# A change to a kernel

A Trainium2 kernel in Tile for eight cores. Each change is traced through the code before it is run; then its result is given, and at the end why.

## The inputs

From the reference program:

~~~python
kernel_name = 'mk_sandwich_d1_jaxref_r4_15874d'
~~~

The reference program's inputs, by name, type and shape, before any split over the cores:

~~~text
L0_attn_x: bfloat16 [4, 512, 1024]
L0_attn_w_qkv: bfloat16 [1536, 1024]
L0_attn_b_qkv: bfloat16 [1536]
L0_attn_w_o: bfloat16 [1024, 1024]
L0_attn_b_o: bfloat16 [1024]
L0_ffn_gate_w: bfloat16 [8, 1024]
L0_ffn_base_w: bfloat16 [1024, 1024]
L0_ffn_base_b: bfloat16 [1024]
L0_ffn_lora_A: bfloat16 [8, 16, 1024]
L0_ffn_lora_B: bfloat16 [8, 1024, 16]
~~~

## The kernel

This version passes the check below.

~~~python
import math
from contextlib import ExitStack
import ml_dtypes
import numpy as np
import concourse.bass as bass
import concourse.tile as tile
from concourse import mybir
from concourse.kernels.custom_comms.operand import DstId, remote_transfer
from concourse.libnrt import (
    PhysicalAddress,
    get_dma_mask_from_physical,
    logical_to_physical_core_id,
)
BF = mybir.dt.bfloat16
F32 = mybir.dt.float32
ACT = mybir.ActivationFunctionType
ALU = mybir.AluOpType
AX = mybir.AxisListType
GROUPS = [list(range(8))]
EPS = 1e-5
def input_shard_spec():
    return {
        "L0_attn_x": (("core_a", "core_b"), None, None),
        "L0_attn_w_o": (("core_a", "core_b", "hbm"), None),
        "L0_ffn_base_w": (("core_a", "core_b", "hbm"), None),
        "L0_ffn_lora_A": (("core_a", "core_b", "hbm"), None, None),
        "L0_ffn_lora_B": (None, ("core_a", "core_b", "hbm"), None),
    }
def _consts():
    p = np.arange(128)
    t = np.arange(512)
    inv = 1.0 / 10000.0 ** (np.arange(0, 32, 2, dtype=np.float32) / 32)
    ang = t[None, :].astype(np.float32) * inv[(p % 32) // 2][:, None]
    cos = np.cos(ang)
    sin = np.sin(ang) * np.where(p % 2 == 0, -1.0, 1.0)[:, None]
    perm = np.zeros((128, 128), np.float32)
    perm[p ^ 1, p] = 1.0
    ident = np.eye(128, dtype=np.float32)
    mask = np.zeros((128, 512), np.float32)
    mask[:, 384:] = np.where(p[None, :] > p[:, None], -1e30, 0.0)
    sel = np.zeros((128, 4, 128), np.float32)
    for j in range(4):
        sel[32 * j, j, :] = -1.0
    blk = (p[:, None] // 32 == np.arange(4)[None, :]).astype(np.float32)
    ones = np.ones((128, 128), np.float32)
    bc = np.zeros((128, 128), np.float32)
    bc[2:4, :] = 1.0
    parts = [ident, perm, ones, bc, cos, sin, blk, mask, sel.reshape(128, 512)]
    return np.concatenate(parts, 1).astype(ml_dtypes.bfloat16)
C_ID, C_PERM, C_ONE, C_BC, C_COS, C_SIN, C_BLK, C_END = np.cumsum(
    [0, 128, 128, 128, 128, 512, 512, 4]
).tolist()
SAFE = 63.0
def kernel(tc, ins, outs):
    nc = tc.nc
    out = outs[0]
    x = ins["L0_attn_x"]
    w_qkv, b_qkv = ins["L0_attn_w_qkv"], ins["L0_attn_b_qkv"]
    w_o, b_o = ins["L0_attn_w_o"], ins["L0_attn_b_o"]
    gate_w = ins["L0_ffn_gate_w"]
    base_w, base_b = ins["L0_ffn_base_w"], ins["L0_ffn_base_b"]
    lora_A, lora_B = ins["L0_ffn_lora_A"], ins["L0_ffn_lora_B"]
    scale = 1.0 / math.sqrt(32.0)
    of = out.rearrange("b s d -> (b s) d")
    ctab = nc.inline_tensor(_consts(), name="ctab")
    hs_sp = nc.sync.partition_id() % 2
    hs_pl = nc.gpsimd.partition_id() % 2
    with (
        tc.sbuf_pool(name="sb", bufs=1) as sb,
        tc.psum_pool(name="ps", bufs=2) as ps,
        nc.allow_low_precision("bf16 intermediates"),
        nc.allow_non_contiguous_dma("small weights"),
        ExitStack() as es,
        ExitStack() as early,
    ):
        ea = early.enter_context(tc.sbuf_pool(name="ea", bufs=1))
        wk = early.enter_context(tc.sbuf_pool(name="wk", bufs=2))
        nc.scalar.preload_act_table_set("natural_log_exp_and_others")
        xs = ea.tile([128, 4, 1024], BF, name="xs")
        ct = sb.tile([128, C_END], BF, name="ct")
        wq = ea.tile([128, 6, 1024], BF, name="wq")
        wor = ea.tile([128, 1024], BF, name="wor")
        wbs = ea.tile([128, 1024], BF, name="wbs")
        las = ea.tile([16, 1024], BF, name="las")
        lbs = ea.tile([128, 8, 16], BF, name="lbs")
        gws = ea.tile([8, 1024], BF, name="gws")
        w2 = ea.tile([2, 6, 128], BF, name="w2")
        bvb = ea.tile([128, 1], BF, name="bvb")
        brows = sb.tile([128, 2, 1024], BF, name="brows")
        xo = sb.tile([128, 2, 1024], BF, name="xo")
        def load_x(t, eng):
            eng.dma_start(out=xs[:, t, :], in_=x[0, t * 128 : (t + 1) * 128, :])
        def load_q(g):
            rows = w_qkv[bass.ds(hs_sp * 512, 512), :]
            nc.sync.dma_start(
                out=wq[:, g, :],
                in_=rows.rearrange("(j g d) i -> g j d i", j=4, g=4)[g],
            )
        epst = sb.tile([128, 1], F32, name="epst")
        warm = ea.tile([128, 512], BF, name="warm")
        nc.gpsimd.memset(warm[:], 1.0)
        nc.gpsimd.memset(epst[:], EPS)
        minus = sb.tile([128, 128], BF, name="minus")
        nc.gpsimd.memset(minus[:], -1.0)
        nc.scalar.dma_start(out=ct[:, 0:C_COS], in_=ctab[:, 0:C_COS])
        load_x(0, nc.sync)
        load_x(1, nc.scalar)
        def load_kv(i):
            nc.sync.dma_start(
                out=wq[:, 4 + i, :],
                in_=w_qkv[bass.ds(hs_sp * 128 + 1024 + 256 * i, 128), :],
            )
        load_kv(0)
        load_x(2, nc.sync)
        load_x(3, nc.scalar)
        load_q(0)
        nc.sync.dma_start(out=ct[:, C_COS:], in_=ctab[:, C_COS:C_END])
        load_kv(1)
        for g in range(1, 4):
            load_q(g)
        nc.sync.dma_start(out=wor[:], in_=w_o[:, :])
        nc.sync.dma_start(out=wbs[:], in_=base_w[:, :])
        nc.sync.dma_start(
            out=xo[:],
            in_=x[0, bass.ds(hs_sp * 256, 256), :].rearrange("(t p) d -> p t d", t=2),
        )
        nc.gpsimd.dma_start(
            out=w2[1:2, 0:4, :].rearrange("p g (j d) -> p g j d", j=4),
            in_=b_qkv[bass.ds(hs_pl * 512, 512)]
            .rearrange("(j g d) -> g j d", j=4, g=4)
            .unsqueeze(0),
        )
        nc.gpsimd.dma_start(
            out=w2[1:2, 4, :], in_=b_qkv[bass.ds(hs_pl * 128 + 1024, 128)].unsqueeze(0)
        )
        nc.gpsimd.dma_start(
            out=bvb[:], in_=b_qkv[bass.ds(hs_pl * 128 + 1280, 128)].unsqueeze(1)
        )
        nc.gpsimd.dma_start(out=las[:], in_=lora_A[0, :, :])
        nc.gpsimd.dma_start(out=gws[:], in_=gate_w[:, :])
        nc.gpsimd.dma_start(out=lbs[:], in_=lora_B[:, :, :].rearrange("e o r -> o e r"))
        for i, b in enumerate((b_o, base_b)):
            nc.gpsimd.dma_start(
                out=brows[:, i, :], in_=b[:].unsqueeze(0).to_broadcast([128, 1024])
            )
        ident = ct[:, C_ID : C_ID + 128]
        pack_o = ea.tile([128, 1024], BF, name="pack_o")
        pack_f = ea.tile([128, 1280], BF, name="pack_f")
        ag_o = sb.tile([128, 8, 1024], BF, name="ag_o")
        ag_f = sb.tile([128, 8, 1280], BF, name="ag_f")
        xa = sb.tile([128, 4, 256], BF, name="xa")
        groups = [range(a, b) for a, b in ((1, 2), (2, 3), (3, 4), (4, 6), (6, 8))]
        gath = [
            sb.tile([128, len(r), 1024], BF, name=f"gath{t}_{r[0]}")
            for t in range(2)
            for r in groups
        ]
        cc = es.enter_context(
            tc.collective(
                replica_groups=GROUPS,
                shared_outs=[ag_o[:], ag_f[:]]
                + [xa[:]]
                + [a[:] for a in gath],
                sems=13,
            )
        )
        s_ago, s_agf = cc.sems[0:2]
        s_xa, s_out = cc.sems[2], cc.sems[3:13]
        def mm(o, l, r, start=True, stop=True):
            nc.tensor.matmul(o, l, r, start=start, stop=stop, skip_group_check=True)
        def rsqrt(var, scl, name):
            rs = wk.tile([128, 2], F32, name="rs_" + name)
            nc.scalar.activation(
                out=rs[:, 0:1], in_=var, func=ACT.Ln, bias=epst[:], scale=scl
            )
            nc.scalar.activation(
                out=rs[:, 1:2], in_=rs[:, 0:1], func=ACT.Exp, scale=-0.5
            )
            return rs[:, 1:2]
        def ln_stats(halves, name):
            st = wk.tile([128, 2, 6], F32, name="st_" + name)
            for i, h in enumerate(halves):
                nc.vector.bn_stats(out=st[:, i, :], in_=h)
            mv = wk.tile([128, 2], F32, name="mv_" + name)
            nc.vector.bn_aggr(out=mv[:], in_=st[:].rearrange("p a b -> p (a b)"))
            return mv[:, 0:1], rsqrt(mv[:, 1:2], 1.0, name)
        kz = [ea.tile([128, 512], BF, name=f"kz{j}") for j in range(4)]
        wos = ea.tile([128, 2, 4, 128], BF, name="wos")
        iota = sb.tile([128, 8], F32, name="iota")
        xT = ea.tile([128, 8, 512], BF, name="xT")
        wqT = [ea.tile([128, 8, 128], BF, name=f"wqT{i}") for i in range(6)]
        vs = ea.tile([128, 4, 4, 33], BF, name="vs")
        bcol = sb.tile([128, 1], F32, name="bcol")
        qk = [ea.tile([128, 512], BF, name=f"qk{g}") for g in range(4)]
        sq = [ea.tile([128, 512], BF, name=f"sq{g}") for g in range(5)]
        cosr = ea.tile([128, 512], BF, name="cosr")
        sinr = ea.tile([128, 512], BF, name="sinr")
        mv4 = ea.tile([128, 4, 2], F32, name="mv4")
        rs4 = ea.tile([128, 4], F32, name="rs4")
        mc = ea.tile([128, 4, 4], BF, name="mc")
        msT = ea.tile([4, 512], BF, name="msT")
        kfull = ea.tile([128, 512], BF, name="kfull")
        def evac(eng, dst, src):
            if eng == "act":
                nc.scalar.copy(out=dst, in_=src)
            elif eng == "pool":
                nc.gpsimd.tensor_copy(out=dst, in_=src)
            else:
                nc.vector.tensor_copy(out=dst, in_=src)
        def turn(src, dst, eng, tag="t"):
            pt = ps.tile(
                [128, 8, 128], BF, name="pt", tag=tag, bufs=2 if tag == "t" else 1
            )
            for kt in range(8):
                nc.tensor.transpose(pt[:, kt, :], src(kt), ident)
            evac(eng, dst, pt[:])
        def turn_q(i, eng, tag="t"):
            turn(lambda kt: wq[:, i, kt * 128 : (kt + 1) * 128], wqT[i][:], eng, tag)
        def stats1(t):
            st = wk.tile([128, 2, 6], F32, name="st_ln1")
            for i in range(2):
                nc.vector.bn_stats(out=st[:, i, :], in_=xs[:, t, i * 512 : i * 512 + 512])
            nc.vector.bn_aggr(out=mv4[:, t, :], in_=st[:].rearrange("p a b -> p (a b)"))
        def columns():
            lv = wk.tile([128, 4], F32, name="lv")
            nc.scalar.activation(out=lv[:], in_=mv4[:, :, 1], func=ACT.Ln, bias=epst[:])
            nc.scalar.activation(out=rs4[:], in_=lv[:], func=ACT.Exp, scale=-0.5)
            nc.scalar.activation(out=mc[:, :, 1], in_=lv[:], func=ACT.Exp, scale=0.5)
            nc.vector.tensor_scalar(
                out=mc[:, :, 0], in0=mv4[:, :, 0], scalar1=-1.0, scalar2=None,
                op0=ALU.mult,
            )
            nc.vector.tensor_copy(out=mc[:, :, 2], in_=rs4[:])
            nc.vector.tensor_sub(out=mc[:, :, 3], in0=rs4[:], in1=mc[:, :, 2])
        def rows():
            pm = ps.tile([4, 512], BF, name="pm4", tag="t")
            for t in range(4):
                nc.tensor.transpose(pm[:, t * 128 : (t + 1) * 128], mc[:, t, :], ident)
            nc.vector.tensor_copy(out=msT[:], in_=pm[:])
            pr = ps.tile([128, 512], F32, name="prs", tag="t")
            mm(pr[:], ct[0:4, C_BC : C_BC + 128], msT[:])
            return pr
        def tables(pr):
            for dst, src in ((cosr, C_COS), (sinr, C_SIN)):
                nc.vector.tensor_mul(out=dst[:], in0=pr[:], in1=ct[:, src : src + 512])
        def row_sums(pw, i, g, first):
            for kt in range(8):
                mm(
                    pw[:, i, :], ct[:, C_ONE : C_ONE + 1], wqT[g][:, kt, :],
                    first and kt == 0, kt == 7,
                )
        def turn_x(t, eng, tag="t"):
            turn(
                lambda kt: xs[:, t, kt * 128 : (kt + 1) * 128],
                xT[:, :, t * 128 : (t + 1) * 128], eng, tag,
            )
        def proj_mm(pq, g, h, first):
            hs = slice(h * 256, (h + 1) * 256)
            for kt in range(8):
                mm(pq[:, hs], wqT[g][:, kt, :], xT[:, kt, hs], first and kt == 0, False)
        def proj_end(pq, g):
            mm(pq, w2[:, g, :], msT[0:2, :], False, True)
        def rope_in(pq, eng):
            qb = wk.tile([128, 512], BF, name="qb", bufs=3)
            evac(eng, qb[:], pq)
            return qb
        def rope_turn(qb):
            pr = ps.tile([128, 512], F32, name="pr", tag="t")
            mm(pr[:], ct[:, C_PERM : C_PERM + 128], qb[:])
            return pr
        def rope_cos(qb, eng):
            t1 = wk.tile([128, 512], BF, name="t1", bufs=3)
            eng.tensor_mul(out=t1[:], in0=qb[:], in1=cosr[:])
            return t1
        def rope_sin(pr):
            t2 = wk.tile([128, 512], BF, name="t2", bufs=3)
            nc.vector.tensor_mul(out=t2[:], in0=pr[:], in1=sinr[:])
            return t2
        def rope_sum(g, t1, t2):
            dst = qk[g] if g < 4 else kfull
            nc.vector.tensor_add(out=dst[:], in0=t1[:], in1=t2[:])
        def spread(js):
            for j in js:
                r = slice(32 * j, 32 * j + 32)
                nc.vector.tensor_copy(out=kz[j][r, :], in_=kfull[r, :])
        def square(g):
            src = qk[g] if g < 4 else kfull
            nc.gpsimd.tensor_mul(out=sq[g][:], in0=src[:], in1=src[:])
        wbc = ea.tile([128, 1024], BF, name="wbc")
        def centre():
            st = wk.tile([128, 2, 6], F32, name="st_b")
            for i in range(2):
                nc.vector.bn_stats(out=st[:, i, :], in_=wbs[:, i * 512 : (i + 1) * 512])
            mv = wk.tile([128, 2], F32, name="mv_b")
            nc.vector.bn_aggr(out=mv[:], in_=st[:].rearrange("p a b -> p (a b)"))
            nc.vector.tensor_scalar(
                out=wbc[:], in0=wbs[:], scalar1=mv[:, 0:1], scalar2=None,
                op0=ALU.subtract,
            )
        def big():
            return ps.tile([128, 2, 512], F32, name="pqb", tag="big")[:, 0, :]
        with tc.manual_schedule(
            engines={
                mybir.EngineType.PE, mybir.EngineType.Activation,
                mybir.EngineType.DVE, mybir.EngineType.Pool,
            }
        ):
            hs_pe = nc.tensor.partition_id() % 2
            def idle(n):
                wz = ps.tile([128, 512], F32, name="wz", tag="t")
                for i in range(n):
                    mm(wz[:], warm[:, 0:128], warm[:])
            idle(4)
            nc.gpsimd.memset(vs[:, :, :, 32], 1.0)
            nc.gpsimd.iota(
                iota[:], pattern=[[1, 8]], base=0, channel_multiplier=0,
                allow_small_or_imprecise_dtypes=True,
            )
            for j in range(4):
                nc.gpsimd.memset(kz[j][:], 0.0)
            for t in range(4):
                stats1(t)
            turn_x(0, "act")
            turn_x(1, "act")
            turn_q(4, "act", "o0")
            turn_x(2, "act")
            turn_x(3, "act", "o1")
            pqk, pq0 = big(), big()
            proj_mm(pqk, 4, 0, True)
            turn_q(0, "act")
            pwk = ps.tile([1, 2, 128], F32, name="pwk", tag="o0", bufs=1)
            row_sums(pwk, 0, 4, True)
            proj_mm(pqk, 4, 1, False)
            columns()
            nc.scalar.copy(out=w2[0:1, 4, :], in_=pwk[:, 0, :])
            prs = rows()
            proj_end(pqk, 4)
            tables(prs)
            qbk = rope_in(pqk, "act")
            pwq = ps.tile([1, 4, 128], F32, name="pwq", tag="o1", bufs=1)
            row_sums(pwq, 0, 0, True)
            nc.scalar.copy(out=w2[0:1, 0, :], in_=pwq[:, 0, :])
            proj_mm(pq0, 0, 0, True)
            t1k = rope_cos(qbk, nc.gpsimd)
            prk = rope_turn(qbk)
            t2k = rope_sin(prk)
            proj_mm(pq0, 0, 1, False)
            proj_end(pq0, 0)
            qb0 = rope_in(pq0, "act")
            t1q = rope_cos(qb0, nc.vector)
            prq = rope_turn(qb0)
            rope_sum(4, t1k, t2k)
            spread((0, 1))
            t2q = rope_sin(prq)
            rope_sum(0, t1q, t2q)
            spread((2, 3))
            turn_q(5, "act")
            row_sums(pwk, 1, 5, False)
            nc.scalar.copy(out=w2[0:1, 5, :], in_=pwk[:, 1, :])
            nc.gpsimd.tensor_copy(out=bcol[:], in_=bvb[:])
            square(4)
            square(0)
            for g in range(1, 4):
                turn_q(g, "act")
                row_sums(pwq, g, g, False)
            nc.scalar.copy(out=w2[0:1, 1:4, :], in_=pwq[:, 1:4, :])
            centre()
        def project(g, n):
            pq = ps.tile([128, 512], F32, name="pq", tag="t")
            for kt in range(8):
                mm(pq[:], wqT[g][:, kt, :], xT[:, kt, :], kt == 0, False)
                if kt % n == n - 1 and kt < 7:
                    yield
            proj_end(pq[:], g)
            qb = rope_in(pq[:], "dve")
            t1 = rope_cos(qb, nc.vector)
            yield
            yield
            rope_sum(g, t1, rope_sin(rope_turn(qb)))
            square(g)
        def packs():
            for a in range(2):
                nc.gpsimd.tensor_copy(
                    out=wos[:, a, :, :].rearrange("p g (j d) -> p g j d", j=4),
                    in_=wor[:, a * 512 : (a + 1) * 512].rearrange(
                        "p (j g d) -> p g j d", j=4, g=4
                    ),
                )
            turn(
                lambda i: wos[:, i // 4, i % 4, :],
                pack_o[:].rearrange("p (a b) -> p a b", a=8), "dve",
            )
            cc.remote_dma_broadcast_einops(
                ag_o[:], pack_o[:], remote_sem=s_ago, repeat="R p f -> S p R f"
            )
            yield
            turn(
                lambda kt: wbc[:, kt * 128 : (kt + 1) * 128],
                pack_f[:, 0:1024].rearrange("p (a b) -> p a b", a=8), "dve",
            )
            yield
            pt = ps.tile([128, 8, 128], BF, name="pt", tag="t")
            for kt in range(8):
                nc.tensor.transpose(
                    pt[:, 0, kt * 16 : (kt + 1) * 16],
                    las[:, kt * 128 : (kt + 1) * 128], ident[0:16, 0:16],
                )
                nc.tensor.transpose(
                    pt[:, 2, kt * 8 : (kt + 1) * 8],
                    gws[:, kt * 128 : (kt + 1) * 128], ident[0:8, 0:8],
                )
            nc.tensor.transpose(pt[:, 1, :], lbs[:].rearrange("p e r -> p (e r)"), ident)
            nc.vector.tensor_copy(
                out=pack_f[:, 1024:1280], in_=pt[:, 0:2, :].rearrange("p a b -> p (a b)")
            )
            nc.vector.tensor_copy(
                out=gT[:].rearrange("p a b -> p (a b)"), in_=pt[:, 2, 0:64]
            )
            cc.remote_dma_broadcast_einops(
                ag_f[:], pack_f[:], remote_sem=s_agf, repeat="R p f -> S p R f"
            )
            cc.wait_inc(s_ago, 16, acquire=[ag_o[:]])
            cc.wait_inc(s_agf, 16, acquire=[ag_f[:]])
        gT = sb.tile([128, 8, 8], BF, name="gT")
        aT = ea.tile([128, 2, 4, 256], BF, name="aT")
        def row_max(q, mT, mpad, cs):
            m32 = wk.tile([128, 4, 4], F32, name="m32", bufs=1)
            for qt in range(4):
                w = (qt + 1) * 128
                for j in range(4):
                    s = ps.tile([128, 512], F32, name="s", tag="t")
                    mm(s[:, 0:w], q[:, qt * 128 : w], kz[j][:, 0:w])
                    junk = wk.tile([128, 512], BF, name="junk", bufs=1)
                    nc.vector.tensor_tensor_reduce(
                        out=junk[:, 0:w], in0=s[:, 0:w], in1=cs[:, 512 - w : 512],
                        scale=1.0, scalar=-3e38, op0=ALU.add, op1=ALU.max,
                        accum_out=m32[:, qt, j : j + 1],
                    )
            nc.gpsimd.tensor_copy(
                out=mpad[:].rearrange("p q (j r) -> p q j r", j=4)[:, :, :, 0],
                in_=m32[:],
            )
            pm = ps.tile([128, 512], BF, name="pm", tag="t")
            for qt in range(4):
                nc.tensor.transpose(
                    pm[:, qt * 128 : (qt + 1) * 128], mpad[:, qt, :], ident
                )
            nc.vector.tensor_copy(out=mT[:], in_=pm[:])
        def scores(q, kt, jp, mT=None, cs=None):
            q0 = kt * 128
            w = 512 - q0
            pT = wk.tile([128, 2, 512], BF, name="pT", bufs=6)
            if mT is None:
                st = ps.tile([128, 2, 512], F32, name="st", tag="big")
            for jj in range(2):
                j = jp * 2 + jj
                if mT is not None:
                    s1 = ps.tile([128, 512], F32, name="s1", tag="t")
                    mm(s1[:, 0:w], kz[j][:, q0 : q0 + 128], q[:, q0:512], True, False)
                    mm(
                        s1[:, 0:w], cs[:, 512 + 128 * j : 640 + 128 * j],
                        mT[:, q0:512], False, True,
                    )
                    nc.scalar.activation(
                        out=pT[:, jj, 0:w], in_=s1[:, 0:w], func=ACT.Exp, scale=scale
                    )
                else:
                    mm(st[:, jj, 0:w], kz[j][:, q0 : q0 + 128], q[:, q0:512])
            if mT is None:
                nc.scalar.activation(
                    out=pT[:, :, 0:w], in_=st[:, :, 0:w], func=ACT.Exp, scale=scale
                )
            nc.gpsimd.affine_select(
                out=pT[:, :, 0:128], in_=pT[:, :, 0:128], pattern=[[0, 2], [1, 128]],
                compare_op=ALU.is_ge, fill=0.0, base=0, channel_multiplier=-1,
            )
            return pT
        def new_po():
            po = [ps.tile([128, 512], F32, name="po", tag=f"o{h}", bufs=1) for h in range(2)]
            return [t[:, 0:264].rearrange("p (t j e) -> p t j e", t=2, j=4) for t in po]
        def weigh(po, kt, jp, pT):
            for jj in range(2):
                j = jp * 2 + jj
                for qt in range(kt, 4):
                    mm(
                        po[qt // 2][:, qt % 2, j, 0:33],
                        pT[:, jj, (qt - kt) * 128 : (qt - kt + 1) * 128],
                        vs[:, kt, j, :],
                        kt == 0 and j == 0 and qt % 2 == 0, kt == qt,
                    )
        def normalise(po, h):
            rz = wk.tile([128, 2, 4], F32, name="rz")
            am = wk.tile([128, 2, 4, 32], BF, name="am")
            nc.vector.reciprocal(out=rz[:], in_=po[h][:, :, :, 32])
            nc.vector.tensor_mul(
                out=am[:], in0=po[h][:, :, :, 0:32],
                in1=rz[:].unsqueeze(3).to_broadcast([128, 2, 4, 32]),
            )
            return am
        def flip(dst, am):
            pa = ps.tile([128, 2, 128], BF, name="pa", tag="t")
            for i in range(2):
                nc.tensor.transpose(
                    pa[:, i, :], am[:, i, :, :].rearrange("p j d -> p (j d)"), ident
                )
            nc.vector.tensor_scalar(
                out=dst, in0=pa[:].rearrange("p a b -> p (a b)"),
                scalar1=bcol[:], scalar2=None, op0=ALU.add,
            )
        def check_norms():
            pn = ps.tile([128, 5, 4, 4], F32, name="pn", tag="t")
            for g in range(5):
                for t in range(4):
                    mm(
                        pn[:, g, t, :], sq[g][:, t * 128 : (t + 1) * 128],
                        ct[:, C_BLK : C_BLK + 4],
                    )
                yield
            n2 = sb.tile([128, 2], BF, name="n2")
            nc.vector.tensor_reduce(
                out=n2[:, 0:1], in_=pn[:, 0:4, :, :].rearrange("p a b c -> p (a b c)"),
                axis=AX.X, op=ALU.max,
            )
            nc.vector.tensor_reduce(
                out=n2[:, 1:2], in_=pn[:, 4, :, :].rearrange("p b c -> p (b c)"),
                axis=AX.X, op=ALU.max,
            )
            yield
            pn2 = ps.tile([1, 2, 128], BF, name="pn2", tag="t")
            for i in range(2):
                nc.tensor.transpose(pn2[:, i, :], n2[:, i : i + 1], ident)
            nm = sb.tile([1, 2], F32, name="nm")
            nc.vector.tensor_reduce(out=nm[:], in_=pn2[:], axis=AX.X, op=ALU.max)
            bound = sb.tile([1, 1], F32, name="bound")
            nc.vector.tensor_mul(out=bound[:], in0=nm[:, 0:1], in1=nm[:, 1:2])
            nc.vector.tensor_scalar(
                out=flag[:], in0=bound[:], scalar1=(SAFE / scale) ** 2, scalar2=None,
                op0=ALU.is_gt,
            )
        flag = sb.tile([1, 1], mybir.dt.int32, name="flag")
        def halves(tag):
            if tag == "o":
                return [
                    ps.tile([128, 512], F32, name="pbo", tag=f"o{n}", bufs=1)[:]
                    for n in range(2)
                ]
            b = ps.tile([128, 2, 512], F32, name="pbig", tag=tag)
            return [b[:, n, :] for n in range(2)]
        def wo_bias(py):
            for n in range(2):
                mm(py[n], ident, brows[:, 0, n * 512 : (n + 1) * 512], True, False)
        def wo_part(py, lhs, half, g, last):
            for n in range(2):
                mm(
                    py[n].rearrange("p (r o) -> p r o", r=4), lhs,
                    ag_o[:, 4 * n : 4 * n + 4, bass.ds((half * 4 + g) * 128, 128)],
                    False, last,
                )
        def wo_own(py, t, g):
            wo_part(
                py,
                aT[:, bass.ds(hs_pe, 1), g, t * 128 : (t + 1) * 128].rearrange(
                    "p a b -> p (a b)"
                ),
                hs_pe, g, False,
            )
        def wo_other(py, t, g):
            wo_part(py, xa[:, g, t * 128 : (t + 1) * 128], 1 - hs_pe, g, g == 3)
        steps = [(g, kt, jp) for g in range(4) for kt in range(4) for jp in range(2)]
        def chain(*gens):
            for g in gens:
                yield from g
                yield
        extra = chain(
            project(1, 4), project(2, 4), packs(), project(3, 3), check_norms()
        )
        with tc.manual_schedule(
            engines={mybir.EngineType.PE, mybir.EngineType.DVE}
        ):
            pTs, pos, flips = {}, {}, []
            def step_scores(i):
                g, kt, jp = steps[i]
                return scores(qk[g][:], kt, jp)
            for i in (0, 1):
                pTs[i] = step_scores(i)
            pv = ps.tile([128, 4, 128], F32, name="pv", tag="o0", bufs=1)
            for t in range(4):
                for kt in range(8):
                    mm(
                        pv[:, t, :], xT[:, kt, t * 128 : (t + 1) * 128],
                        wqT[5][:, kt, :], t == 0 and kt == 0, False,
                    )
                mm(
                    pv[:, t, :], msT[0:1, t * 128 : (t + 1) * 128], w2[0:1, 5, :],
                    False, True,
                )
            nc.vector.tensor_mul(
                out=vs[:, :, :, 0:32], in0=pv[:].rearrange("p t (j d) -> p t j d", j=4),
                in1=rs4[:].unsqueeze(2).unsqueeze(3).to_broadcast([128, 4, 4, 32]),
            )
            def weigh_step(i):
                g, kt, jp = steps[i]
                if g not in pos:
                    pos[g] = new_po()
                weigh(pos[g], kt, jp, pTs.pop(i))
                if jp == 1 and kt % 2:
                    flips.append((i + 3, aT[:, kt // 2, g, :], normalise(pos[g], kt // 2)))
            for i in range(len(steps)):
                if i + 2 < len(steps):
                    pTs[i + 2] = step_scores(i + 2)
                if i:
                    weigh_step(i - 1)
                next(extra, None)
                while flips and flips[0][0] <= i:
                    flip(*flips.pop(0)[1:])
            for _ in extra:
                pass
            py0 = halves("big")
            wo_bias(py0)
            weigh_step(len(steps) - 1)
            early_g = (0, 1)
            wo_own(py0, 0, 0)
            unsafe = nc.values_load(flag[:], min_val=0, max_val=1)
            for f in flips:
                flip(*f[1:])
            wo_own(py0, 0, 1)
        with tc.If(unsafe > 0):
            cs = ea.tile([128, 1024], BF, name="cs")
            nc.sync.dma_start(out=cs[:], in_=ctab[:, C_END:])
            mT = ea.tile([128, 512], BF, name="mT")
            mpad = ea.tile([128, 4, 128], BF, name="mpad")
            nc.gpsimd.memset(mpad[:], 0.0)
            qg = ea.tile([128, 512], BF, name="qg")
            ag = ea.tile([128, 2, 256], BF, name="ag")
            qa = ea.tile([128, 4, 512], BF, name="qa")
            for g in range(4):
                nc.vector.tensor_copy(out=qa[:, g, :], in_=qk[g][:])
            with tc.For_i(0, 4, 1) as g:
                nc.vector.tensor_copy(
                    out=qg[:], in_=qa[:, bass.ds(g, 1), :].rearrange("p a b -> p (a b)")
                )
                row_max(qg, mT, mpad, cs)
                po = new_po()
                for kt in range(4):
                    for jp in range(2):
                        weigh(po, kt, jp, scores(qg, kt, jp, mT, cs))
                for h in range(2):
                    flip(ag[:, h, :], normalise(po, h))
                nc.vector.tensor_copy(
                    out=aT[:, :, bass.ds(g, 1), :].rearrange("p h a b -> p h (a b)"),
                    in_=ag[:],
                )
            wo_bias(py0)
            for g in early_g:
                wo_own(py0, 0, g)
        for arm in tc.SwitchCoreId([mybir.EngineType.Pool], n=128):
            rank = arm.logical % 8
            base = arm.logical - rank
            dst = logical_to_physical_core_id(
                base + (rank ^ 1), arm.node_id_4, trn_type="TRN2"
            )
            pa = PhysicalAddress.from_phys(dst)
            free = get_dma_mask_from_physical(arm.pa.phys, dst)
            engines = [e for e in range(16) if free >> e & 1]
            cc.remote_dma_fused(
                [
                    remote_transfer(
                        dst_ids=[DstId(rid=pa.rid, pnc=pa.pnc)],
                        dma_engine_mask=sum(1 << e for e in engines[8 * i : 8 * i + 8]),
                        remote_sem=s_xa.sem,
                        src=aT[:, ~rank & 1, 2 * i : 2 * i + 2, :].rearrange(
                            "p a b -> p (a b)"
                        ),
                        dst=xa[:, 2 * i : 2 * i + 2, :].rearrange("p a b -> p (a b)"),
                    )
                    for i in range(2)
                ]
            )
        cc.wait_inc(s_xa, 16, acquire=[xa[:]])
        def store(ob, t):
            for arm in tc.SwitchCoreId(
                [mybir.EngineType.Pool, mybir.EngineType.SP], n=128
            ):
                rank = arm.logical % 8
                phys = [
                    logical_to_physical_core_id(
                        arm.logical - rank + r, arm.node_id_4, trn_type="TRN2"
                    )
                    for r in range(8)
                ]
                masks = [get_dma_mask_from_physical(p, phys[0]) for p in phys]
                if rank:
                    pa = PhysicalAddress.from_phys(phys[0])
                    i = [rank in r for r in groups].index(True)
                    cc.remote_dma_fused(
                        [
                            remote_transfer(
                                dst_ids=[DstId(rid=pa.rid, pnc=pa.pnc)],
                                dma_engine_mask=masks[rank],
                                remote_sem=s_out[len(groups) * t + i].sem,
                                src=ob[:],
                                dst=gath[len(groups) * t + i][:, rank - groups[i][0], :],
                            )
                        ]
                    )
                else:
                    nc.sync.dma_start(out=of[t * 128 : (t + 1) * 128, :], in_=ob[:])
                    for i, rs in enumerate(groups):
                        k = len(groups) * t + i
                        cc.wait_inc(
                            s_out[k],
                            sum(bin(masks[r]).count("1") for r in rs),
                            acquire=[gath[k][:]],
                        )
                        nc.sync.dma_start(
                            out=of[rs[0] * 256 : (rs[-1] + 1) * 256, :].rearrange(
                                "(r t p) d -> t p r d", t=2, p=128
                            )[t],
                            in_=gath[k][:],
                        )
        pys = [py0, None]
        c = [{}, {}]
        def rstd_of(var, bias, name):
            rs = wk.tile([128, 2], F32, name="rs_" + name)
            nc.scalar.activation(out=rs[:, 0:1], in_=var, func=ACT.Ln, bias=bias)
            nc.scalar.activation(
                out=rs[:, 1:2], in_=rs[:, 0:1], func=ACT.Exp, scale=-0.5
            )
            return rs
        def stats(parts, name):
            st = wk.tile([128, 2, 6], F32, name="st_" + name)
            for i, h in enumerate(parts):
                nc.vector.bn_stats(out=st[:, i, :], in_=h)
            mv = wk.tile([128, 2], F32, name="mv_" + name)
            nc.vector.bn_aggr(out=mv[:], in_=st[:].rearrange("p a b -> p (a b)"))
            return mv
        def stats_y(t):
            c[t]["mv1"] = stats(pys[t], "lny")
            c[t]["rs1"] = rstd_of(c[t]["mv1"][:, 1:2], epst[:], "lny")
        def residual(t):
            x1 = c[t]["x1"] = wk.tile([128, 1024], BF, name="x1")
            for n in range(2):
                ns = slice(n * 512, (n + 1) * 512)
                if t:
                    yb = wk.tile([128, 512], BF, name="yb")
                    nc.scalar.mul(out=yb[:], in_=pys[t][n], mul=c[t]["rs1"][:, 1:2])
                    nc.vector.tensor_add(out=x1[:, ns], in0=yb[:], in1=xo[:, t, ns])
                    continue
                nc.vector.scalar_tensor_tensor(
                    out=x1[:, ns], in0=pys[t][n], scalar=c[t]["rs1"][:, 1:2],
                    in1=xo[:, t, ns], op0=ALU.mult, op1=ALU.add,
                )
        def turn_x1(t, ns=(0, 1)):
            if 0 in ns:
                c[t]["x2T"] = [
                    wk.tile([128, 4, 128], BF, name=f"x2T{n}") for n in range(2)
                ]
            x2T = c[t]["x2T"]
            for n in ns:
                pt = ps.tile([128, 4, 128], BF, name="pt", tag="t")
                for i in range(4):
                    kt = 4 * n + i
                    nc.tensor.transpose(
                        pt[:, i, :], c[t]["x1"][:, kt * 128 : (kt + 1) * 128], ident
                    )
                nc.scalar.copy(out=x2T[n][:], in_=pt[:])
        def x2(t, kt):
            return c[t]["x2T"][kt // 4][:, kt % 4, :]
        def small(shape, dt, name):
            return ps.tile(shape, dt, name=name, tag="t")
        def small_mm(t):
            pl = c[t]["pl"] = small([128, 136], F32, "pl")
            for kt in range(8):
                mm(pl[:, 128:136], x2(t, kt), gT[:, kt, :], kt == 0, kt == 7)
                mm(
                    pl[:, 0:128].rearrange("p (e r) -> p e r", e=8), x2(t, kt),
                    ag_f[:, :, 1024 + kt * 16 : 1024 + kt * 16 + 16], False, kt == 7,
                )
        def stats_x(t):
            x1 = c[t]["x1"]
            mv = c[t]["mv2"] = stats([x1[:, 0:512], x1[:, 512:1024]], "ln2")
            rs = c[t]["rs2"] = rstd_of(mv[:, 1:2], epst[:], "ln2")
            sd = wk.tile([128, 1], F32, name="sd")
            nc.scalar.activation(out=sd[:], in_=rs[:, 0:1], func=ACT.Exp, scale=0.5)
            dg = c[t]["dg"] = wk.tile([128, 128], BF, name="dg")
            nc.scalar.mul(out=dg[:], in_=ident, mul=sd[:])
            e2 = c[t]["e2"] = wk.tile([128, 1], F32, name="e2")
            nc.vector.tensor_scalar(
                out=e2[:], in0=mv[:, 1:2], scalar1=EPS, scalar2=EPS,
                op0=ALU.add, op1=ALU.mult,
            )
            ps1 = c[t]["ps1"] = wk.tile([128, 1], F32, name="ps1")
            nc.vector.tensor_scalar(
                out=ps1[:], in0=c[t]["mv1"][:, 0:1], scalar1=c[t]["rs1"][:, 1:2],
                scalar2=-1.0, op0=ALU.mult, op1=ALU.mult,
            )
        def route(t):
            pc = wk.tile([128, 136], F32, name="pc")
            nc.vector.scalar_tensor_tensor(
                out=pc[:], in0=nsum[:], scalar=c[t]["mv2"][:, 0:1], in1=c[t]["pl"][:],
                op0=ALU.mult, op1=ALU.add,
            )
            lg = pc[:, 128:136]
            mx = wk.tile([128, 8], F32, name="mx")
            nc.vector.max(out=mx[:], in_=lg)
            gsc = wk.tile([128, 4], F32, name="gsc")
            nc.vector.tensor_sub(out=gsc[:, 0:1], in0=mx[:, 1:2], in1=mx[:, 0:1])
            nc.scalar.activation(
                out=gsc[:, 1:2], in_=gsc[:, 0:1], func=ACT.Exp,
                scale=c[t]["rs2"][:, 1:2],
            )
            ix = wk.tile([128, 8], mybir.dt.uint32, name="ix")
            nc.vector.max_index(out=ix[:], in_max=mx[:], in_values=lg)
            ixf = wk.tile([128, 2], F32, name="ixf")
            nc.vector.tensor_copy(out=ixf[:], in_=ix[:, 0:2])
            c[t]["route"] = pc, gsc, ixf
        def mix(t):
            pc, gsc, ixf = c[t]["route"]
            nc.vector.tensor_scalar(
                out=gsc[:, 2:3], in0=gsc[:, 1:2], scalar1=0.5, scalar2=0.5,
                op0=ALU.mult, op1=ALU.add,
            )
            wf = wk.tile([128, 2, 8], F32, name="wf")
            nc.vector.tensor_scalar(
                out=wf[:, 1, :], in0=iota[:], scalar1=ixf[:, 1:2],
                scalar2=gsc[:, 1:2], op0=ALU.is_equal, op1=ALU.mult,
            )
            nc.vector.reciprocal(out=gsc[:, 3:4], in_=gsc[:, 2:3])
            nc.vector.scalar_tensor_tensor(
                out=wf[:, 0, :], in0=iota[:], scalar=ixf[:, 0:1], in1=wf[:, 1, :],
                op0=ALU.is_equal, op1=ALU.add,
            )
            hs = c[t]["hs"] = wk.tile([128, 8, 16], BF, name="hs")
            nc.vector.scalar_tensor_tensor(
                out=hs[:], in0=pc[:, 0:128].rearrange("p (e r) -> p e r", e=8),
                scalar=gsc[:, 3:4],
                in1=wf[:, 0, :].unsqueeze(2).to_broadcast([128, 8, 16]),
                op0=ALU.mult, op1=ALU.mult,
            )
        def base_mm(t, n, kts=range(8)):
            if "pf" not in c[t]:
                c[t]["pf"] = [halves("big")[0] for n in range(2)] if t else halves("o")
            pf = c[t]["pf"]
            o3 = pf[n].rearrange("p (r o) -> p r o", r=4)
            for kt in kts:
                mm(
                    o3, x2(t, kt),
                    ag_f[:, 4 * n : 4 * n + 4, kt * 128 : (kt + 1) * 128], kt == 0, False,
                )
        def turn_h(t):
            ph = small([128, 128], BF, "ph")
            nc.tensor.transpose(ph[:], c[t]["hs"][:].rearrange("p e r -> p (e r)"), ident)
            hT = c[t]["hT"] = wk.tile([128, 128], BF, name="hT")
            nc.scalar.copy(out=hT[:], in_=ph[:])
        def bias_mm(t):
            for n in range(2):
                mm(
                    c[t]["pf"][n], c[t]["dg"][:],
                    brows[:, 1, n * 512 : (n + 1) * 512], False, False,
                )
        def lora_mm(t):
            for n in range(2):
                mm(
                    c[t]["pf"][n].rearrange("p (r o) -> p r o", r=4), c[t]["hT"][:],
                    ag_f[:, 4 * n : 4 * n + 4, 1152:1280], False, True,
                )
        def stats_f(t):
            mv = stats(c[t]["pf"], "lnf")
            rs = c[t]["rsf"] = rstd_of(mv[:, 1:2], c[t]["e2"][:], "lnf")
            k = c[t]["k"] = wk.tile([128, 2], F32, name="k")
            nc.vector.tensor_scalar(
                out=k[:, 0:1], in0=mv[:, 0:1], scalar1=-1.0, scalar2=None, op0=ALU.mult
            )
        def last(t):
            pf, x1, k, rs = (c[t][i] for i in ("pf", "x1", "k", "rsf"))
            on = [wk.tile([128, 512], BF, name=f"on{n}") for n in range(2)]
            ob = wk.tile([128, 1024], BF, name="ob")
            nc.scalar.mul(out=on[0][:], in_=pf[0], mul=rs[:, 1:2])
            nc.vector.scalar_tensor_tensor(
                out=on[1][:], in0=pf[1], scalar=rs[:, 1:2], in1=x1[:, 512:1024],
                op0=ALU.mult, op1=ALU.add,
            )
            nc.vector.tensor_scalar(
                out=k[:, 1:2], in0=k[:, 0:1], scalar1=rs[:, 1:2],
                scalar2=c[t]["ps1"][:], op0=ALU.mult, op1=ALU.add,
            )
            nc.scalar.activation(
                out=ob[:, 512:1024], in_=on[1][:], func=ACT.Identity, bias=k[:, 1:2]
            )
            c[t]["on"], c[t]["ob"] = on[0], ob
        def last_half(t):
            k, x1, on, ob = (c[t][i] for i in ("k", "x1", "on", "ob"))
            nc.vector.scalar_tensor_tensor(
                out=ob[:, 0:512], in0=on[:], scalar=k[:, 1:2], in1=x1[:, 0:512],
                op0=ALU.add, op1=ALU.add,
            )
            return ob
        nsum = sb.tile([128, 136], F32, name="nsum")
        manual = {
            mybir.EngineType.PE, mybir.EngineType.Activation, mybir.EngineType.DVE,
        }
        with tc.manual_schedule(engines=manual):
            for g in (2, 3):
                wo_own(py0, 0, g)
            pn = ps.tile([128, 136], F32, name="pn", tag="t")
            for kt in range(8):
                mm(pn[:, 128:136], minus[:], gT[:, kt, :], kt == 0, kt == 7)
                mm(
                    pn[:, 0:128].rearrange("p (e r) -> p e r", e=8), minus[:],
                    ag_f[:, :, 1024 + kt * 16 : 1024 + kt * 16 + 16], False, kt == 7,
                )
            nc.vector.tensor_copy(out=nsum[:], in_=pn[:])
            py1 = pys[1] = halves("big")
            wo_bias(py1)
            for g in range(4):
                wo_other(py0, 0, g)
            for g in range(4):
                wo_own(py1, 1, g)
            for g in range(2):
                wo_other(py1, 1, g)
        early.close()
        wk = late = es.enter_context(
            tc.sbuf_pool(name="late", bufs=2, reuse_waits="tile")
        )
        with tc.manual_schedule(engines=manual):
            stats_y(0)
            residual(0)
            turn_x1(0, (0,))
            wo_other(py1, 1, 2)
            turn_x1(0, (1,))
            wo_other(py1, 1, 3)
            small_mm(0)
            stats_x(0)
            stats_y(1)
            base_mm(0, 0)
            route(0)
            mix(0)
            residual(1)
            base_mm(0, 1, range(6))
            turn_h(0)
            turn_x1(1)
            base_mm(0, 1, range(6, 8))
            stats_x(1)
            bias_mm(0)
            lora_mm(0)
            small_mm(1)
            stats_f(0)
            base_mm(1, 0)
            route(1)
            last(0)
            ob = last_half(0)
            mix(1)
            base_mm(1, 1)
            bias_mm(1)
            turn_h(1)
            lora_mm(1)
        store(ob, 0)
        with tc.manual_schedule(engines=manual):
            stats_f(1)
            last(1)
            ob = last_half(1)
        store(ob, 1)
~~~

## The check

Each version is built for the chip and then run in the instruction-level simulator with its race detector on. The run must end, and the outputs must be finite and agree with the reference within bounds. A version can fail by a data race, a semaphore race, a deadlock, NaN or inf, wrong values, a read of memory that it has not written, or a refusal by the build. The simulator fills memory that was never written with NaN and refuses most reads of bytes that still belong to an earlier tile. Tile gives a tile its slot at its first write; tiles of one tag take their slots in the order in which the code first writes them, while other ready work may be reordered; a deadlock over slots is found when the kernel is built. The race detector takes semaphore waits and drains, with what follows from them, as order. Queue order serves between TensorE's matmuls and transposes, except in the row-tile case below; on another engine it does not order a compute instruction's write after an earlier compute instruction's read, whatever the distance. It also counts as data races, when nothing orders them, two engines on one PSUM bank and 32-partition quadrant, reads included; two matmuls from different row tiles of one tiling mode into one bank and quadrant; and two Pool instructions in which different Q7 cores both read or both write the same 16 partitions, the cores being counted from each operand's start partition. A wait on an engine's compute instruction covers its earlier compute instructions. Most reads of SBUF or PSUM bytes last written under another tensor's name are refused, padding included.

## Change 1, to the kernel above

~~~diff
--- before.py
+++ after.py
@@ -102,7 +102,7 @@
         nc.gpsimd.memset(epst[:], EPS)
         minus = sb.tile([128, 128], BF, name="minus")
         nc.gpsimd.memset(minus[:], -1.0)
-        nc.scalar.dma_start(out=ct[:, 0:C_COS], in_=ctab[:, 0:C_COS])
+        nc.sync.dma_start(out=ct[:, 0:C_COS], in_=ctab[:, 0:C_COS])
         load_x(0, nc.sync)
         load_x(1, nc.scalar)
         def load_kv(i):
@@ -125,24 +125,25 @@
             in_=x[0, bass.ds(hs_sp * 256, 256), :].rearrange("(t p) d -> p t d", t=2),
         )
         nc.gpsimd.dma_start(
-            out=w2[1:2, 0:4, :].rearrange("p g (j d) -> p g j d", j=4),
+            out=w2[1:2, 1:5, :].rearrange("p g (j d) -> p g j d", j=4),
             in_=b_qkv[bass.ds(hs_pl * 512, 512)]
             .rearrange("(j g d) -> g j d", j=4, g=4)
             .unsqueeze(0),
         )
         nc.gpsimd.dma_start(
-            out=w2[1:2, 4, :], in_=b_qkv[bass.ds(hs_pl * 128 + 1024, 128)].unsqueeze(0)
+            out=w2[1:2, 0, :], in_=b_qkv[bass.ds(hs_pl * 128 + 1024, 128)].unsqueeze(0)
         )
         nc.gpsimd.dma_start(
             out=bvb[:], in_=b_qkv[bass.ds(hs_pl * 128 + 1280, 128)].unsqueeze(1)
         )
-        nc.gpsimd.dma_start(out=las[:], in_=lora_A[0, :, :])
-        nc.gpsimd.dma_start(out=gws[:], in_=gate_w[:, :])
-        nc.gpsimd.dma_start(out=lbs[:], in_=lora_B[:, :, :].rearrange("e o r -> o e r"))
-        for i, b in enumerate((b_o, base_b)):
-            nc.gpsimd.dma_start(
-                out=brows[:, i, :], in_=b[:].unsqueeze(0).to_broadcast([128, 1024])
-            )
+        def late_loads():
+            nc.gpsimd.dma_start(out=las[:], in_=lora_A[0, :, :])
+            nc.gpsimd.dma_start(out=gws[:], in_=gate_w[:, :])
+            nc.gpsimd.dma_start(out=lbs[:], in_=lora_B[:, :, :].rearrange("e o r -> o e r"))
+            for i, b in enumerate((b_o, base_b)):
+                nc.gpsimd.dma_start(
+                    out=brows[:, i, :], in_=b[:].unsqueeze(0).to_broadcast([128, 1024])
+                )
         ident = ct[:, C_ID : C_ID + 128]
         pack_o = ea.tile([128, 1024], BF, name="pack_o")
         pack_f = ea.tile([128, 1280], BF, name="pack_f")
@@ -243,12 +244,20 @@
         def tables(pr):
             for dst, src in ((cosr, C_COS), (sinr, C_SIN)):
                 nc.vector.tensor_mul(out=dst[:], in0=pr[:], in1=ct[:, src : src + 512])
-        def row_sums(pw, i, g, first):
+        csum = ea.tile([128, 6], BF, name="csum")
+        def slot(g):
+            return (g + 1) % 5 if g < 5 else 5
+        def row_sums(g, eng):
+            pc = ps.tile([128, 1], F32, name="pcs", tag="t")
+            i = slot(g)
             for kt in range(8):
-                mm(
-                    pw[:, i, :], ct[:, C_ONE : C_ONE + 1], wqT[g][:, kt, :],
-                    first and kt == 0, kt == 7,
-                )
+                mm(pc[:], wqT[g][:, kt, :], ct[:, C_ONE : C_ONE + 1], kt == 0, kt == 7)
+            evac(eng, csum[:, i : i + 1], pc[:])
+            return i
+        def sum_rows(i, eng):
+            pw = ps.tile([1, 128], BF, name="pwr", tag="t")
+            nc.tensor.transpose(pw[:], csum[:, i : i + 1], ident)
+            evac(eng, w2[0:1, i, :], pw[:])
         def turn_x(t, eng, tag="t"):
             turn(
                 lambda kt: xs[:, t, kt * 128 : (kt + 1) * 128],
@@ -259,7 +268,7 @@
             for kt in range(8):
                 mm(pq[:, hs], wqT[g][:, kt, :], xT[:, kt, hs], first and kt == 0, False)
         def proj_end(pq, g):
-            mm(pq, w2[:, g, :], msT[0:2, :], False, True)
+            mm(pq, w2[:, (g + 1) % 5, :], msT[0:2, :], False, True)
         def rope_in(pq, eng):
             qb = wk.tile([128, 512], BF, name="qb", bufs=3)
             evac(eng, qb[:], pq)
@@ -305,19 +314,11 @@
                 mybir.EngineType.DVE, mybir.EngineType.Pool,
             }
         ):
-            hs_pe = nc.tensor.partition_id() % 2
             def idle(n):
                 wz = ps.tile([128, 512], F32, name="wz", tag="t")
                 for i in range(n):
                     mm(wz[:], warm[:, 0:128], warm[:])
             idle(4)
-            nc.gpsimd.memset(vs[:, :, :, 32], 1.0)
-            nc.gpsimd.iota(
-                iota[:], pattern=[[1, 8]], base=0, channel_multiplier=0,
-                allow_small_or_imprecise_dtypes=True,
-            )
-            for j in range(4):
-                nc.gpsimd.memset(kz[j][:], 0.0)
             for t in range(4):
                 stats1(t)
             turn_x(0, "act")
@@ -327,50 +328,62 @@
             turn_x(3, "act", "o1")
             pqk, pq0 = big(), big()
             proj_mm(pqk, 4, 0, True)
-            turn_q(0, "act")
-            pwk = ps.tile([1, 2, 128], F32, name="pwk", tag="o0", bufs=1)
-            row_sums(pwk, 0, 4, True)
+            row_sums(4, "act")
+            columns()
+            turn_q(0, "dve", "o0")
             proj_mm(pqk, 4, 1, False)
-            columns()
-            nc.scalar.copy(out=w2[0:1, 4, :], in_=pwk[:, 0, :])
             prs = rows()
+            sum_rows(slot(4), "act")
             proj_end(pqk, 4)
             tables(prs)
             qbk = rope_in(pqk, "act")
-            pwq = ps.tile([1, 4, 128], F32, name="pwq", tag="o1", bufs=1)
-            row_sums(pwq, 0, 0, True)
-            nc.scalar.copy(out=w2[0:1, 0, :], in_=pwq[:, 0, :])
+            row_sums(0, "act")
+            for j in range(4):
+                nc.gpsimd.memset(kz[j][:], 0.0)
+            late_loads()
             proj_mm(pq0, 0, 0, True)
             t1k = rope_cos(qbk, nc.gpsimd)
+            sum_rows(slot(0), "act")
             prk = rope_turn(qbk)
             t2k = rope_sin(prk)
             proj_mm(pq0, 0, 1, False)
             proj_end(pq0, 0)
+            hs_pe = nc.tensor.partition_id() % 2
             qb0 = rope_in(pq0, "act")
             t1q = rope_cos(qb0, nc.vector)
+            turn_q(5, "act", "o0")
             prq = rope_turn(qb0)
             rope_sum(4, t1k, t2k)
             spread((0, 1))
             t2q = rope_sin(prq)
             rope_sum(0, t1q, t2q)
             spread((2, 3))
-            turn_q(5, "act")
-            row_sums(pwk, 1, 5, False)
-            nc.scalar.copy(out=w2[0:1, 5, :], in_=pwk[:, 1, :])
+            turn_q(1, "act", "o1")
+            row_sums(5, "act")
+            sum_rows(slot(5), "act")
+            row_sums(1, "act")
+            sum_rows(slot(1), "act")
+            nc.gpsimd.memset(vs[:, :, :, 32], 1.0)
+            nc.gpsimd.iota(
+                iota[:], pattern=[[1, 8]], base=0, channel_multiplier=0,
+                allow_small_or_imprecise_dtypes=True,
+            )
             nc.gpsimd.tensor_copy(out=bcol[:], in_=bvb[:])
             square(4)
             square(0)
-            for g in range(1, 4):
-                turn_q(g, "act")
-                row_sums(pwq, g, g, False)
-            nc.scalar.copy(out=w2[0:1, 1:4, :], in_=pwq[:, 1:4, :])
             centre()
+        def prepare(g):
+            turn_q(g, "dve")
+            yield
+            row_sums(g, "dve")
         def project(g, n):
             pq = ps.tile([128, 512], F32, name="pq", tag="t")
             for kt in range(8):
                 mm(pq[:], wqT[g][:, kt, :], xT[:, kt, :], kt == 0, False)
                 if kt % n == n - 1 and kt < 7:
                     yield
+                if kt == 4 and g > 1:
+                    sum_rows(slot(g), "dve")
             proj_end(pq[:], g)
             qb = rope_in(pq[:], "dve")
             t1 = rope_cos(qb, nc.vector)
@@ -572,7 +585,8 @@
                 yield from g
                 yield
         extra = chain(
-            project(1, 4), project(2, 4), packs(), project(3, 3), check_norms()
+            project(1, 4), prepare(2), project(2, 4), packs(), prepare(3),
+            project(3, 4), check_norms(),
         )
         with tc.manual_schedule(
             engines={mybir.EngineType.PE, mybir.EngineType.DVE}
~~~

### Trace

1. Hunks in order.
 - The load of `ct[:, 0:C_COS]` moves from the scalar queue to sync.
 - The bias loads into `w2` row 1 change slots: q groups to 1:5, k to 0.
 - Loads of `las`, `gws`, `lbs`, `brows` move into `late_loads()`.
 - `csum` [128,6] BF is new. `row_sums` becomes a column sum into PSUM tag `t`, evacuated to `csum`; `sum_rows` transposes that column into `w2` row 0 through tag `t`.
 - `proj_end` reads slot `(g + 1) % 5`.
 - The first manual block is reordered: Pool memsets and iota, `hs_pe`, the `turn_q` calls. Tiles `pwk` (o0) and `pwq` (o1) disappear.
 - `prepare(g)` is new. `project` calls `sum_rows` at kt 4 for g > 1. `extra` gains two `prepare` generators and `project(3, 4)`.

2. Do slot numbers agree among three users? `slot(g)` gives 4→0, 0→1, 1→2, 2→3, 3→4, 5→5. `proj_end` gives 4→0, 0→1, 1→2, 2→3, 3→4. The DMA puts q group g in slot g+1, with destination [1,4,4,32] matching the source, and the k bias in slot 0. V reads `w2[0:1, 5, :]`, row 0 only, so the never-written row 1 of slot 5 is not read. All three agree.

3. Is the new sum the same value? The old form was ones as stationary against `wqT` moving, giving [1,128]. The new one has `wqT[g][:, kt, :]` stationary (K=128, M=128) and the ones column moving (N=1), giving [128,1] with the same sums over kt, start at kt 0. `C_ONE` is 256. The sum is rounded to bf16 in `csum`; the transpose through `ident` moves it unchanged, and the old copy also rounded once to bf16. The numbers are equal up to fp32 summation order.

4. Operand legality: `sum_rows` transposes `csum[:, i:i+1]` into a BF [1,128] PSUM tile, the same shapes and dtype as `pn2` with `n2`. Only TensorE writes these PSUM tiles, and ACT or DVE evacuates them; Pool does not touch PSUM. Each column of `csum` is written by the evacuation before the transpose that reads it.

5. Could first-block tag `t` block? From `row_sums(4)` the order is pcs(4), pm4, prs, pwr(4), pcs(0), pwr(0), prk, prq, pcs(5), pwr(5), pcs(1), pwr(1), over two slots.
 - pwr(4) needs pm4's slot, freed by the DVE copy to `msT`, which stands before it. `prs` still holds the other slot.
 - pcs(0) can take pwr(4)'s slot after its ACT copy, or prs's after `tables`. `tables` on DVE needs only `prs` and `ct`.
 - prk and prq are freed by `t2k` and `t2q`. `t2k` precedes `t1q` on DVE, so prk does not wait on `qb0`.
 
 Each release lies behind work already issued on PE.

6. ACT order: copies for x0, x1, q4, x2, x3; pcs(4); Ln and two Exps; pwr(4); qbk; pcs(0); pwr(0); qb0; q5; q1; pcs(5); pwr(5); pcs(1); pwr(1). PE produces the sources in this order, and Ln needs only `mv4` from the DVE statistics and `epst` from the early Pool memset. On DVE `turn_q(0)`'s copy comes after the `columns` operations, which wait for ACT's `rs4`; that waits on pcs(4), issued by PE before `turn_q(0)`. No circle forms.

7. Tags o0 and o1. o0 holds turn_q(4), turn_q(0), turn_q(5), then `pv`; o1 holds turn_x(3), turn_q(1), then `po`. Every occupant has its evacuation written at once, on ACT or DVE, before the next first write. The removed `pwk` and `pwq` take their holds with them, and their copies to `w2` are replaced by pwr copies.

8. Pool order: kz memsets, five DMA issues, `t1k`, the `vs` ones, iota, `bcol`, squares. `spread` writes kz on DVE after the memsets in code; the memsets depend on nothing. Could `rope_sum(4)` be stuck behind Pool? `t1k` waits for qbk and `cosr`, neither of which needs Pool's later work. The ones column of `vs` is set before the first `weigh`, and `pv` fills columns 0:32 in the next block. `iota` is read only in `mix`. Tile orders these pairs by semaphores, and all these Pool operands start at partition 0, so core numbering matches.

9. Moved loads: `las`, `gws`, `lbs` are first read in `packs`, `brows` in `wo_bias`, both after `late_loads()` in code. `ct` is first read through `ident` in `turn_x(0)`, after its sync DMA; Tile waits for its completion, so the shared queue is not relied upon. `hs_pe` is first used in `wo_own`, after its new position.

10. Does `qk[g]` get written before scores read it? `step_scores(i + 2)` runs ahead of `next(extra)` in trip i. Group 1 begins at step 8, trip 6, so six calls may precede it; group 2 at trip 14, fourteen calls; group 3 at trip 22, twenty-two calls.
 - `project(1, 4)` yields at kt 3 and twice later, then chain's yield: calls 1 to 4. 4 ≤ 6.
 - `prepare(2)`: calls 5, 6. `project(2, 4)`: 7 to 10. 10 ≤ 14.
 - `packs`: 11 to 13. `prepare(3)`: 14, 15. `project(3, 4)`: 16 to 19. 19 ≤ 22.
 - `check_norms`: six yields plus the end, 20 to 26, within 32 trips; `flag` is written before `values_load`.

11. Slots in `project(2)`: `pq` keeps one `t` slot across a yield. Between calls `flip` may take the other and its DVE copy frees it. At kt 4 `pw` takes that other slot; its DVE evacuation comes before `proj_end`, which needs slot 3. At most two live tiles exist. The transpose sits in the middle of `pq`'s accumulation: the Trainium skill's PSUM page says a clear covers the bank containing the output, and the two tiles occupy different banks, so `pq` keeps its bits. For g = 1, slot 2 was filled in the first block by `sum_rows(slot(1), "act")`.

12. Weights for groups 2 and 3: `prepare` writes `wqT[g]` by DVE and the column sum one call later; `project(g)` reads both afterwards. `packs` still precedes `project(3)`, and its broadcasts and waits keep their counts of 16. `centre()` still stands before `packs` reads `wbc`.

13. Space: `csum` adds 12 bytes per partition before padding; PSUM remains t 2, big 4, o0 1, o1 1, or 8 banks.

14. No place leads to a failure. The riskiest new access is `pw` in `project`, inside an open accumulation with one `t` slot left; `evac(eng, w2[0:1, i, :], pw[:])`, written before `proj_end`, closes it. The remaining doubt is builder behaviour for one-column matmuls and the reordered block. The forecast is a pass.

Verdict before the run: it passes the check (chance of passing: 88 in 100).

### Result

The version passed the check.

## Why change 1 passed

A near version read memory that it had not written, or went out of bounds:

~~~text
concourse.bass_interp.WorkerFailure: Worker process crashed during simulation: 1 (exit code 1), 2 (exit code 1), 3 (exit code 1), 4 (exit code 1), 5 (exit code 1), 6 (exit code 1), 7 (exit code 1), 8 (exit code 1)
Worker 1 raised RuntimeError: Attempt to read data for sbuf tensor qk1_181 (id: 52) accessed memory that's uninitialized
(The other workers' errors are in this exception's `raised`, and on stderr.)
~~~

From that version to this one:

~~~diff
--- before.py
+++ after.py
@@ -377,6 +377,4 @@
             yield
             row_sums(g, "dve")
-            yield
-            sum_rows(slot(g), "dve")
         def project(g, n):
             pq = ps.tile([128, 512], F32, name="pq", tag="t")
@@ -385,4 +383,6 @@
                 if kt % n == n - 1 and kt < 7:
                     yield
+                if kt == 4 and g > 1:
+                    sum_rows(slot(g), "dve")
             proj_end(pq[:], g)
             qb = rope_in(pq[:], "dve")
@@ -586,5 +586,5 @@
                 yield
         extra = chain(
-            prepare(2), project(1, 4), project(2, 4), prepare(3), packs(),
+            project(1, 4), prepare(2), project(2, 4), packs(), prepare(3),
             project(3, 4), check_norms(),
         )
~~~

The tightest place is the hand-paced generator. Trip i runs `pTs[i + 2] = step_scores(i + 2)` before `next(extra, None)`, so trip 6 reads `qk[1]` (step 8 is the first of group 1) after only six calls. A read placed in the code before its write has no producer to wait for; that rule follows from the code and the message.

Here `project(1, 4)` stands first in `extra`. It yields after kt 3 and twice after the rope input, so `rope_sum` runs in call 4. `qk[2]` is complete in call 10 of the 14 allowed, and `qk[3]` in call 19 of 22.

The near version put `prepare(2)` first, and its second `yield` made it three calls. `project(1, 4)` then took calls 4 to 7, and `rope_sum` fell in call 7, after trip 6 had read the tile. The message names `qk1_181` as uninitialized, which is that tile. The new order of `extra` gives call 4. Dropping the extra `yield` would alone have given call 6, by count (not run).

The renumbered `w2` slots also hold: the loads, `slot(g)` and `proj_end` agree for g = 0 to 4.

On a chip. No chip run of this version is shown, and a pass in the simulator leaves that open.

The trace in hindsight. The forecast was right. Step 10 decided it: it counted generator calls against the trip that first reads each group, 4 against 6, 10 against 14 and 19 against 22, and all three recount correctly, as do calls 20 to 26 for `check_norms`. The closing step ranked `pw` inside the open accumulation as the riskiest access; the near run shows that the call order was the narrower place, though step 10 had closed it. The pass settles, in the simulator, the stated doubt about one-column matmuls and the reordered first block.

To carry over. When work is inserted into a hand-paced generator chain, count the calls, including the chain's own yield, up to each write, and compare them with the number made before the loop trip that first reads that tile.
